# A change to a kernel

A Trainium2 kernel in raw Bass. Each change is traced through the code before it is run; then its result is given, and at the end why.

## The inputs

From the reference program:

~~~python
kernel_name = 'mk_decoder_postln_d4_seqx_r8_6c4b97'
~~~

The reference program's inputs, by name, type and shape:

~~~text
x: float32 [128, 64, 128]
ctx_1024: float32 [128, 64, 128]
itok_Bx1xSx1_0_63: int32 [128, 1, 64, 1]
mask_BxS2_ik0: int32 [128, 64]
L0_attn_wq: float32 [128, 128]
L0_attn_wk: float32 [128, 128]
L0_attn_wv: float32 [128, 128]
L0_attn_wo: float32 [128, 128]
L0_xattn_q_norm_w: float32 [8]
L0_xattn_k_norm_w: float32 [8]
L0_xattn_proj_w: float32 [128, 128]
L0_xattn_proj_b: float32 [128]
L0_ffn_router_weight: float32 [128, 8]
L0_ffn_w1: float32 [8, 128, 352]
L0_ffn_w2: float32 [8, 176, 128]
L1_attn_Wq: float32 [1024, 128]
L1_attn_Wk: float32 [256, 128]
L1_attn_Wv: float32 [256, 128]
L1_attn_Wo: float32 [128, 1024]
L1_xattn_Wq: float32 [128, 128]
L1_xattn_bq: float32 [128]
L1_xattn_Wk: float32 [128, 128]
L1_xattn_bk: float32 [128]
L1_xattn_Wv: float32 [128, 128]
L1_xattn_bv: float32 [128]
L1_xattn_Wo: float32 [128, 128]
L1_xattn_bo: float32 [128]
L1_ffn_in_proj_w: float32 [384, 128]
L1_ffn_in_proj_b: float32 [384]
L1_ffn_out_proj_w: float32 [128, 128]
L1_ffn_out_proj_b: float32 [128]
L1_ffn_ln1_g: float32 [128]
L1_ffn_ln1_b: float32 [128]
L1_ffn_ln2_g: float32 [128]
L1_ffn_ln2_b: float32 [128]
L1_ffn_w_group: float32 [128, 4]
L1_ffn_b_group: float32 [4]
L1_ffn_w_expert: float32 [4, 128, 2]
L1_ffn_b_expert: float32 [4, 2]
L1_ffn_w1: float32 [8, 128, 256]
L1_ffn_b1: float32 [8, 256]
L1_ffn_w2: float32 [8, 256, 128]
L1_ffn_b2: float32 [8, 128]
L2_attn_Wq: float32 [128, 128]
L2_attn_bq: float32 [128]
L2_attn_Wk: float32 [128, 128]
L2_attn_bk: float32 [128]
L2_attn_Wv: float32 [128, 128]
L2_attn_bv: float32 [128]
L2_attn_Wo: float32 [128, 128]
L2_attn_bo: float32 [128]
L2_xattn_Wq: float32 [128, 128]
L2_xattn_bq: float32 [128]
L2_xattn_Wk: float32 [128, 128]
L2_xattn_bk: float32 [128]
L2_xattn_Wv: float32 [128, 128]
L2_xattn_bv: float32 [128]
L2_xattn_Wo: float32 [128, 128]
L2_xattn_bo: float32 [128]
L2_ffn_ln_scale: float32 [128]
L2_ffn_ln_bias: float32 [128]
L2_ffn_attn_w: float32 [128, 128]
L2_ffn_attn_b: float32 [128]
L2_ffn_gate_w: float32 [8, 128]
L2_ffn_w1: float32 [8, 128, 512]
L2_ffn_b1: float32 [8, 512]
L2_ffn_w2: float32 [8, 512, 128]
L2_ffn_b2: float32 [8, 128]
L2_ffn_next_w: float32 [128, 128]
L2_ffn_next_b: float32 [128]
L3_attn_norm1_w: float32 [128]
L3_attn_Wx: float32 [128, 128]
L3_attn_Wy: float32 [128, 128]
L3_attn_conv_w: float32 [4, 128]
L3_attn_conv_b: float32 [128]
L3_attn_Wi: float32 [128, 128]
L3_attn_Wa: float32 [128, 128]
L3_attn_lam: float32 [128]
L3_attn_Wo: float32 [128, 128]
L3_attn_norm2_w: float32 [128]
L3_attn_Wg: float32 [128, 512]
L3_attn_Wu: float32 [128, 512]
L3_attn_Wd: float32 [512, 128]
L3_xattn_ln_q_w: float32 [128]
L3_xattn_ln_q_b: float32 [128]
L3_xattn_w_q: float32 [128, 128]
L3_xattn_b_q: float32 [128]
L3_xattn_ln_k_w: float32 [128]
L3_xattn_ln_k_b: float32 [128]
L3_xattn_w_k: float32 [128, 128]
L3_xattn_b_k: float32 [128]
L3_xattn_ln_v_w: float32 [128]
L3_xattn_ln_v_b: float32 [128]
L3_xattn_w_v: float32 [128, 128]
L3_xattn_b_v: float32 [128]
L3_xattn_ln_o_w: float32 [128]
L3_xattn_ln_o_b: float32 [128]
L3_xattn_w_o: float32 [128, 128]
L3_xattn_b_o: float32 [128]
L3_ffn_W_r: float32 [128, 128]
L3_ffn_W_k: float32 [128, 128]
L3_ffn_W_v: float32 [128, 128]
L3_ffn_mu_r: float32 [128]
L3_ffn_mu_k: float32 [128]
~~~

## The kernel

This version passes the check below. Parts that the changes do not touch are left out, as marked.

~~~python
from contextlib import ExitStack
import numpy as np
import concourse.bass as bass
from concourse import mybir
NB, SEQ, D = 128, 64, 128
HEADS, HD = 16, 8
P = 128
TOK = NB * SEQ
TILES = TOK // P
PAIRS = TILES // 2
BATCH = 512
NBATCH = TOK // BATCH
KVH, GD = 4, 64
HP, HQ = HEADS // 2, HEADS // 4
VW = 2 * HD + 2
# ... lines 16 to 20 left out
SQ = ["I", "IQ", "SWAP", "L0q", "L0qs", "L0k", "L0ks", "L0v", "L0o", "L0xo",
# ... lines 22 to 32 left out
        self.sem, self.base = ctx.enter_context(nc.semaphore(name)), 0
# ... lines 34 to 46 left out
def pace(eng, S):
    eng.sem_inc(S["paced"].sem, 1)
# ... lines 49 to 52 left out
    def sb(self, name, shape, dt=F32):
        return self.enter_context(self.nc.sbuf_tensor(f"{self.layer}_{name}", shape, dt))
    def pb(self, name, shape, dt=F32):
        return self.enter_context(self.nc.psum_tensor(f"{self.layer}_{name}", shape, dt))
class At:
    def __init__(self, i, c, n=TILES):
        self.i, self.c, self.n = i, c, n
        self.ok = i is not None or 0 <= c < n
        self.t = c if i is None else i * 4 + c
        self.par = c % 2
# ... lines 63 to 70 left out
def pipeline(eng, slot, ahead=3):
# ... lines 72 to 77 left out
    for c in range(first + 4 * turns, TILES + 6):
        slot(At(None, c))
def long_pipeline(eng, slot, drain):
# ... lines 81 to 86 left out
    for c in range(first + 4 * turns, TILES + drain):
        slot(At(None, c))
def build(nc, io, out):
    ctx = ExitStack()
    with ctx:
        S = Signals(ctx, nc)
        def sb(name, shape, dt=F32):
            return ctx.enter_context(nc.sbuf_tensor(name, shape, dt))
        def pb(name, shape, dt=F32):
            return ctx.enter_context(nc.psum_tensor(name, shape, dt))
        X = sb("X", [P, TILES, D])
        W = sb("W", [P, len(SQ), D])
# ... lines 99 to 105 left out
        maskk = sb("maskk", [P, TILES, SEQ], BF16)
        stat = sb("stat", [P, TILES, HEADS])
        stat2 = sb("stat2", [P, TILES, HEADS])
# ... lines 109 to 115 left out
        cellq = sb("cellq", [P, TILES], I32)
        ident = W[:, SQ.index("I"), :]
# ... lines 118 to 122 left out
        with nc.Block() as block:
# ... lines 124 to 132 left out
            def _(v):
# ... lines 134 to 137 left out
                nc.vector.tensor_copy(idb[:, :], ident)
# ... lines 139 to 142 left out
        def attention(L, q, k, v, o, qs=None, ks=None, gq=None, gqs=None, gk=None, gks=None, bq=None, bqs=None, bk=None, bks=None, bv=None, bo=None,
# ... lines 144 to 147 left out
            XR = mem.sb("XR", [P, 2, 2, D])
            XT = mem.sb("XT", [P, 2, 2 * P])
            CT = mem.sb("CT", [P, 2, 2 * P])
            CR = mem.sb("CR", [P, 2, 2 * P])
            CN = mem.sb("CN", [P, 2, 2, D])
            RA = mem.sb("RA", [P, 2, 2, 2 * P])
            MI = mem.sb("MI", [P, 2, 2 * P], I32)
            MF = mem.sb("MF", [P, 2, 2 * P])
# ... lines 156 to 168 stand in the diff
            rs = mem.sb("rs", [P, 2, 2, 2])
            st6o = mem.sb("st6o", [P, 2, 6])
            mvo = mem.sb("mvo", [P, 2, 2])
            rso = mem.sb("rso", [P, 2, 2])
            OL = mem.sb("OL", [P, 2, D])
            psS = mem.pb("psS", [P, 4, 2 * HQ, SEQ])
# ... lines 175 to 181 stand in the diff
            turn_c = cross and norm is not None
            raw = cross and norm != "ln"
            zero = zeros[:, 0:1]
            heads4 = lambda ap: ap.rearrange("p (r b) k -> p r b k", r=4)
            def made(eng, name, n):
                if after(n):
                    eng.wait_ge(S[name].sem, S[name].base + n)
            with nc.Block() as block:
                @block.vector
                def _(dv):
                    nc.vector.memset(VB[:, :, :, :, :], 0.0).then_inc(S["zeroed"].sem, 1)
                    nc.vector.memset(KB[:, 0, :, :, :], 0.0)
                    dv.wait_ge(S["zeroed"].sem, S["zeroed"].base + 1)
                    nc.vector.memset(VB[0:64, :, :, :, 2 * HD:2 * HD + 1], 1.0)
                    nc.vector.memset(VB[64:128, :, :, :, 2 * HD + 1:VW], 1.0)
# ... lines 197 to 203 left out
            if bv is not None and not ln_o:
                with nc.Block() as block:
                    @block.vector
                    def _(dv):
                        nc.vector.tensor_scalar(colb[:, 0, :], ident, 0.0, bv, ALU.mult, ALU.add).then_inc(S["prep"].sem, 1)
                        dv.wait_ge(S["prep_pe"].sem, S["prep_pe"].base + 1)
                        nc.vector.tensor_tensor(rowx[:, 0, :], psJ, bo, ALU.add)
                    @block.tensor
                    def _(pe):
                        pe.wait_ge(S["prep"].sem, S["prep"].base + 1)
                        nc.tensor.matmul(psJ, colb[:, 0, :], o, start=True, stop=True).then_inc(S["prep_pe"].sem, 1)
# ... lines 215 to 225 left out
            def reached(T, n, last):
                return n if T.i is not None else min(n, last)
            heads = lambda ap: ap.rearrange("p t (h d) -> p (t h) d", d=HD)
            drain = 5 + e
            with nc.Block() as block:
                @block.sync
                def _(sp):
                    def slot(T):
# ... lines 234 to 241 left out
                        if turn_c and R_.ok:
                            made(sp, "ctx_normed", R_.p - 1)
                            pace(sp, S)
                            sp.dma_start(CS[:, R_.u, :, :], io["ctx"][bass.ds(R_.p * 256, 256), :].rearrange("(t p) d -> p t d", p=P)).then_inc(parity_sem("rows_in", R_), 16)
                        if keymask and N.ok:
                            made(sp, "mask_used", N.p - 1)
                            pace(sp, S)
                            sp.dma_start(MI[:, N.u, :], io["mask"][bass.ds(N.p * 256, 256)].partition_broadcast(P)).then_inc(parity_sem("mask_in", N), 16)
                        if raw and N.ok:
                            made(sp, "f_v", N.p - 1)
                            pace(sp, S)
# ... lines 253 to 255 left out
                def _(g):
# ... lines 257 to 264 left out
                    def slot(T):
# ... lines 266 to 273 left out
                        if F.par == 1 and F.ok:
                            made(g, "stats", F.t + 1)
# ... lines 276 to 302 left out
                        if A.par == 0 and A.ok and bias_row is not None:
                            made(g, "res", 2 * (A.p - 1))
# ... lines 305 to 307 left out
                def _(pe):
                    def fill_tx(M):
                        made(pe, "xs", M.p + 1)
                        made(pe, "o_tc" if turn_c else "o_q", M.p + 1 if turn_c else M.p)
                        for a in range(2):
                            m = nc.tensor.transpose(psF[:, a * P:a * P + P], XS[:, M.u, a, :], ident)
                        m.then_inc(S["f_tx"].sem, 1)
                    def fill_tc(M):
                        made(pe, "ctx_normed", M.p + 1)
                        made(pe, "o_q", M.p)
                        for a in range(2):
                            m = nc.tensor.transpose(psF[:, a * P:a * P + P], CN[:, M.u, a, :], ident)
# ... lines 320 to 325 left out
                    def fill_v(T):
                        made(pe, "o_k", reached(T, T.p + 2, PAIRS))
# ... lines 328 to 335 left out
                    def scores(T):
# ... lines 337 to 344 left out
                        else:
                            pace(pe, S)
# ... lines 347 to 358 left out
                    def slot(T):
# ... lines 360 to 369 left out
                            made(pe, "o_v", K.p)
                            if K.i is None and K.c == 0:
                                made(pe, "o_k", 1)
                            fill_projection(K, XT, q, qs, "f_q")
                        A = T - 1
# ... lines 375 to 380 stand in the diff
                                    b = hb * 4 + j
                                    m = nc.tensor.transpose(psP[:, hb, j, :], PR[:, A.par, 2 * b:2 * b + 2, :].rearrange("p h k -> p (h k)"), ident)
                                m.then_inc(S[turned].sem, 1)
                        A = T - 2
                        if A.ok:
# ... lines 386 to 396 stand in the diff
                            if turn_c:
                                fill_tc(M)
                            else:
                                fill_tx(M)
                        if T.par == 0 and T.ok:
                            fill_v(T)
                        A = T - 3 - e
                        if A.ok:
                            made(pe, "o_ready" if ln_o else "normed", A.t + 1)
# ... lines 406 to 411 stand in the diff
                        if A.ok:
                            made(pe, "ot", A.t + 1)
                            made(pe, "pt_b", reached(T, T.t, TILES))
                            made(pe, "res", A.t)
                            nc.tensor.matmul(psJ, OT[:, A.par, :], o, start=True, stop=True).then_inc(S["proj"].sem, 1)
                    long_pipeline(pe, slot, drain)
                @block.scalar
                def _(act):
                    def rows_of_x(M):
                        made(act, "f_tx", M.p + 1)
                        made(act, "f_q" if cross else "f_v", M.p - 1)
                        nc.scalar.activation(XT[:, M.u, :], psF[:, 0:256], ACT.Copy).then_inc(S["o_tx"].sem, 1)
                    def slot(T):
                        A = T - 4 - e
                        if A.ok:
                            made(act, "o_turned", A.t + 1)
                            made(act, "proj", A.t - 1)
                            nc.scalar.activation(OT[:, A.par, :], psOT, ACT.Copy).then_inc(S["ot"].sem, 1)
# ... lines 430 to 437 left out
                            made(act, "scores", 2 * K.p - 2)
                            nc.scalar.activation(QT[:, K.u, :], psF[:, 0:256], ACT.Identity, bias=bq if bq is not None else zero).then_inc(S["o_q"].sem, 1)
                        A = T - 1
                        if A.ok:
                            made(act, "pv", A.t - 1)
# ... lines 443 to 448 stand in the diff
                            for a in range(2):
                                m = nc.scalar.activation(VB[64 * a:64 * a + 64, T.u, :, :, a * HD:(a + 1) * HD].rearrange("p s b d -> p (s b) d"),
                                                         psF[64 * a:64 * a + 64, 0:256].rearrange("p (b d) -> p b d", d=HD), ACT.Copy)
                            m.then_inc(S["o_v"].sem, 1)
                        M = T + 3
                        if T.par == 1 and M.ok:
                            if turn_c:
                                made(act, "f_tc", M.p + 1)
                                made(act, "f_k" if raw else "f_v", M.p - 1)
                                nc.scalar.activation(CT[:, M.u, :], psF[:, 0:256], ACT.Copy).then_inc(S["o_tc"].sem, 1)
# ... lines 459 to 467 left out
                def _(dv):
# ... lines 469 to 478 left out
                    def slot(T):
# ... lines 480 to 490 left out
                                nc.vector.scalar_tensor_tensor(KT[:, N.u, :], psF[:, 0:256], bk, MF[:, N.u, :], ALU.add, ALU.mult).then_inc(S["o_k"].sem, 1)
                        if T.par == 1 and K.ok and qs is not None:
                            rope_parts(K, "f_q", "o_q", (part(gq, bq), part(gqs, bqs)), cq, 1, "q_roped")
                        if T.ok:
                            made(dv, "maxed", T.t + 1)
# ... lines 496 to 504 stand in the diff
                            if bias_row is not None:
                                made(dv, "xres", J.p + 1)
                            made(dv, "out_rows", J.p - 1)
                            res = XR[:, J.u, J.par, :] if bias_row is not None else xrow(J.t)
                            nc.vector.tensor_tensor(RB[:, J.u, J.par, :], psJ, res, ALU.add).then_inc(S["res"].sem, 1)
                        if A.ok:
                            made(dv, "recip", A.t + 1)
                            made(dv, "o_ready" if ln_o else "o_turned", A.t - 1)
                            nc.vector.tensor_tensor(ON[:, A.par, :].rearrange("p (b h d) -> p b h d", h=2, d=HD),
                                                    o3[:, :, 0:2 * HD].rearrange("p b (h d) -> p b h d", h=2),
                                                    rden[:, A.par].unsqueeze(3).to_broadcast([P, HP, 2, HD]), ALU.mult).then_inc(S["normed"].sem, 1)
                        if J.ok:
                            made(dv, "res", J.t + 1)
                            nc.vector.bn_stats(st6[:, J.par, :], RB[:, J.u, J.par, :]).then_inc(S["bn"].sem, 1)
                        if ln_o and A.ok:
                            made(dv, "normed", A.t + 1)
                            nc.vector.tensor_tensor(ON[:, A.par, :], ON[:, A.par, :], rowx[:, 1, :], ALU.add).then_inc(S["o_sum"].sem, 1)
                        if J.ok:
                            made(dv, "bn", J.t + 1)
                            pace(nc.vector, S)
                            nc.vector.bn_aggr(mv[:, J.u, J.par, :], st6[:, J.par, :]).then_inc(S["stats"].sem, 1)
# ... lines 526 to 529 left out
                        if ln_o and B.ok:
                            made(dv, "o_rstd", B.t + 1)
                            made(dv, "o_turned", B.t - 1)
                            nc.vector.tensor_scalar(OL[:, B.par, :], ON[:, B.par, :], mvo[:, B.par, 0:1], rso[:, B.par, 1:2], ALU.subtract, ALU.mult).then_inc(S["o_ready"].sem, 1)
                        if ln_o and A.ok:
                            made(dv, "o_bn", A.t + 1)
                            pace(nc.vector, S)
# ... lines 537 to 549 left out
                            m.then_inc(S["out_rows"].sem, 1)
                        M = T + 3
                        if T.par == 1 and M.ok and keymask:
                            parity_wait(dv, "mask_in", M, 16)
                            nc.vector.tensor_scalar(MF[:, M.u, :], MI[:, M.u, :], 0.0, None, ALU.not_equal).then_inc(S["mask_used"].sem, 1)
# ... lines 555 to 561 stand in the diff
            S.advance(dict.fromkeys(("xres",), PAIRS), bias_row is not None)
            S.advance(dict(mask_used=PAIRS, mask_in0=8 * PAIRS, mask_in1=8 * PAIRS), keymask)
            S.advance(dict(ctx_in0=8 * PAIRS, ctx_in1=8 * PAIRS), raw)
            S.advance(dict(rows_in0=8 * PAIRS, rows_in1=8 * PAIRS, ctx_normed=PAIRS, f_tc=PAIRS, o_tc=PAIRS), turn_c)
            S.advance(dict(x_centred=PAIRS), norm == "ln")
            S.advance(dict(unscaled=2 * TILES), affine is not None)
            S.advance(dict(ctx_centred=PAIRS), norm == "ln" and cross)
            S.advance(dict.fromkeys(("o_sum", "o_bn", "o_stats", "o_eps", "o_rstd", "o_ready"), TILES), ln_o)
# ... lines 570 to 576 left out
        def key_masks(which):
            mem = Memory(nc, "masks_" + which)
            MK = mem.sb("MK", [P, TILES * SEQ // 4], I32)
            KEEP = mem.sb("KEEP", [P, TILES * SEQ // 4])
            n = 4
            w = TILES // n
# ... lines 583 to 616 left out
        def source_stats(norm):
            n = 8
            w = TILES // n
# ... lines 620 to 622 left out
            bn = mem.sb("bn", [P, w, 6])
            with nc.Block() as block:
# ... lines 625 to 631 left out
                def _(dv):
                    k = 0
                    for r in range(n):
                        for src_, st in ((X[:, r * w:(r + 1) * w, :], stat), (chunk[:, r % 2, :, :], stat2)):
# ... lines 636 to 645 left out
                            else:
                                for j in range(w):
                                    m = nc.vector.bn_stats(bn[:, j, :], src_[:, j, :])
                                m.then_inc(S["squared"].sem, 1)
                                dv.wait_ge(S["squared"].sem, S["squared"].base + k)
                                for j in range(w):
                                    m = nc.vector.bn_aggr(dst[:, j, 0:2], bn[:, j, :])
# ... lines 653 to 678 left out
        def fold_norms():
# ... lines 680 to 683 left out
            with nc.Block() as block:
                @block.vector
                def _(dv):
                    for n, (w, g_, _, _) in enumerate(mats):
                        nc.vector.tensor_scalar(wp[:, n, :], Wm(w), C(g_), None, ALU.mult)
                    for n, b in enumerate(("L3av", "L3ao", "L3bv")):
                        dst = colb[:, n, :] if n < 2 else bvb[:, :]
                        m = nc.vector.tensor_scalar(dst, ident, 0.0, C(b), ALU.mult, ALU.add)
# ... lines 692 to 698 left out
                def _(pe):
# ... lines 700 to 703 left out
                    nc.tensor.matmul(psF[:, 128:256], bvb[:, :], ident, start=False, stop=True)
# ... lines 705 to 728 left out
        def packed_experts(L, NCH, W1, W2, XS, XT, SG, G, ACC, st, ag, rt, psX, psY, psG, psO, gate3, G3S, G3T, SEL):
            with nc.Block() as block:
# ... lines 731 to 742 left out
                def _(pe):
                    def turn_rows(B):
# ... lines 745 to 747 left out
                        for j in range(TB):
                            m = nc.tensor.transpose(psX[:, j * P:(j + 1) * P], XS[:, B.u, j, :], ident)
                        m.then_inc(S["turned"].sem, 1)
                    def turn_gates(B):
                        pe.wait_ge(S["xt_out"].sem, S["xt_out"].base + B.b + 1)
                        for j in range(TB):
                            m = nc.tensor.transpose(psX[0:24, j * P:(j + 1) * P], G3S[:, B.u, j, :], ident)
                        m.then_inc(S["gt_turned"].sem, 1)
                    def slot(B):
# ... lines 757 to 759 left out
                        for c in range(NCH + 1):
# ... lines 761 to 770 left out
                            if c:
# ... lines 772 to 777 left out
                                for j in range(TB):
                                    m = nc.tensor.matmul(psO[:, j, :], G[:, gb, 0, j * P:(j + 1) * P], W2[:, k, :], start=k == 0 and j == 0, stop=k == NCH - 1, skip_group_check=True)
# ... lines 780 to 786 left out
                def _(act):
                    def rows(B):
                        act.wait_ge(S["turned"].sem, S["turned"].base + B.b + 1)
                        nc.scalar.activation(XT[:, B.u, :], psX[:, :], ACT.Copy).then_inc(S["xt_out"].sem, 1)
                    def gates(B):
                        act.wait_ge(S["gt_turned"].sem, S["gt_turned"].base + B.b + 1)
                        nc.scalar.activation(G3T[0:24, B.u, :], psX[0:24, :], ACT.Copy).then_inc(S["gt_out"].sem, 1)
# ... lines 794 to 810 left out
                def _(dv):
                    def slot(B):
                        A = B - 1
                        if B.ok:
                            for c in range(NCH):
# ... lines 816 to 824 left out
                                if c == 0 and A.ok:
# ... lines 826 to 828 left out
                                    nc.vector.tensor_tensor(ACC[:, A.u], psO[:, :, :], X[:, A.tiles(), :], ALU.add).then_inc(S["o_added"].sem, 1)
# ... lines 830 to 833 left out
                        elif A.ok:
                            dv.wait_ge(S["o_done"].sem, S["o_done"].base + A.b * NCH + NCH)
                            dv.wait_ge(S["out_rows"].sem, S["out_rows"].base + A.b - 1)
                            nc.vector.tensor_tensor(ACC[:, A.u], psO[:, :, :], X[:, A.tiles(), :], ALU.add).then_inc(S["o_added"].sem, 1)
# ... lines 838 to 841 left out
            S.advance(dict.fromkeys(("xs", "turned", "xt_out", "gt_turned", "gt_out", "o_added", "bn", "stats", "var_eps", "rstd", "out_rows"), NBATCH))
            S.advance(dict.fromkeys(("hidden", "hidden2", "silu", "product", "g_ready", "o_done"), NBATCH * NCH))
        def moe(L, ne, fc, fw, gated, w1, w2, extra, XO=None):
# ... lines 845 to 852 left out
            LG = mem.sb("LG", [P, TILES, 16])
            gate = mem.sb("gate", [P, TILES, ne])
# ... lines 855 to 862 left out
            t1, t2, t3, t4 = (mem.sb(f"t{n}", [P, TILES, 8]) for n in range(4))
            psX = mem.pb("psX", [P, BATCH])
            psY = mem.pb("psY", [P, 2, 2, BATCH])
            if gated:
                psG = mem.pb("psG", [P, 2, BATCH])
                psO = mem.pb("psO", [P, TB, D])
                psL = psO
                gate3 = mem.sb("gate3", [P, TILES, 3, ne])
                G3S, G3T = mem.sb("G3S", [P, 2, TB, 3 * ne]), mem.sb("G3T", [P, 2, BATCH], BF16)
                SEL32, SEL = mem.sb("SEL32", [P, NCH, P]), mem.sb("SEL", [P, NCH, P], BF16)
                part = mem.sb("part", [P, TILES, ne], BF16)
            else:
                psL = mem.pb("psL", [P, TB, 128])
                psO = mem.pb("psO", [P, 2, TB, D])
# ... lines 877 to 895 left out
            with nc.Block() as block:
# ... lines 897 to 904 left out
                def _(pe):
                    def slot(B):
# ... lines 907 to 909 left out
                        for j in range(TB):
                            m = nc.tensor.transpose(psX[:, j * P:(j + 1) * P], XS[:, B.u, j, :], ident)
# ... lines 912 to 920 left out
                def _(act):
                    def slot(B):
# ... lines 923 to 925 left out
                        nc.scalar.activation(XT[:, B.u, :], psX[:, :], ACT.Copy).then_inc(S["xt_out"].sem, 1)
# ... lines 927 to 938 left out
            T_ = [P, TILES]
            with nc.Block() as block:
                cnt = [0]
                @block.vector
                def _(dv):
# ... lines 944 to 947 left out
                    b3 = lambda ap, n: ap.unsqueeze(2).to_broadcast([P, TILES, n])
# ... lines 949 to 1004 left out
            if gated:
                packed_experts(L, NCH, W1, W2, XS, XT, SG, G, ACC, st, ag, rt, psX, psY, psG, psO, gate3, G3S, G3T, SEL)
                mem.close()
                return
            with nc.Block() as block:
                @block.gpsimd
                def _(g):
                    def slot(B):
# ... lines 1013 to 1021 left out
                        if A.ok:
                            if not gated:
                                g.wait_ge(S["stats"].sem, S["stats"].base + 2 * A.b + 1)
# ... lines 1025 to 1028 left out
                            g.wait_ge(S["stats"].sem, S["stats"].base + k * A.b + k)
# ... lines 1030 to 1036 left out
                def _(pe):
                    def products(B, m):
# ... lines 1039 to 1043 left out
                        for j in range(TB):
                            for c in range(fc):
                                i_ = nc.tensor.matmul(psO[:, ob, j, :], G[:, m % 2, c, j * P:(j + 1) * P], W2[:, m, c, :], start=c == 0, stop=c == fc - 1)
                        i_.then_inc(S["o_done"].sem, 1)
                    def turn_rows(B):
# ... lines 1049 to 1051 left out
                        for j in range(TB):
                            i_ = nc.tensor.transpose(psX[:, j * P:(j + 1) * P], XS[:, B.u, j, :], ident)
                        i_.then_inc(S["turned"].sem, 1)
                    def slot(B):
                        if B.c == 0 and B.i is None:
                            turn_rows(B)
                        for m in range(ne):
# ... lines 1059 to 1072 left out
                            if m == ne - 1 and not gated:
                                if after(B.b):
                                    pe.wait_ge(S["gt_out"].sem, S["gt_out"].base + B.b)
                                for j in range(TB):
                                    i_ = nc.tensor.transpose(psL[0:ne, j, :], GS[:, B.u, j, :], ident)
# ... lines 1078 to 1081 left out
                        if not gated:
                            pe.wait_ge(S["gt_out"].sem, S["gt_out"].base + B.b + 1)
                            pe.wait_ge(S["o_added"].sem, S["o_added"].base + B.b * (ne + 1) + ne - 1)
                            for j in range(TB):
                                i_ = nc.tensor.matmul(psO[:, B.u, j, :], GT[:, B.u, j * P:(j + 1) * P], B2[:, :], start=True, stop=True)
# ... lines 1087 to 1089 left out
                def _(act):
                    def rows(B):
                        act.wait_ge(S["turned"].sem, S["turned"].base + B.b + 1)
                        nc.scalar.activation(XT[:, B.u, :], psX[:, :], ACT.Copy).then_inc(S["xt_out"].sem, 1)
                    def slot(B):
# ... lines 1095 to 1111 left out
                        if not gated:
# ... lines 1113 to 1115 left out
                            nc.scalar.activation(GT[:, B.u, :], psL[0:ne, :, :].rearrange("p t k -> p (t k)"), ACT.Copy).then_inc(S["gt_out"].sem, 1)
                    batches(act, slot, 0, 1)
                @block.vector
                def _(dv):
                    def slot(B):
                        if B.ok:
# ... lines 1122 to 1135 left out
                            if not gated:
# ... lines 1137 to 1139 left out
                                nc.vector.tensor_tensor(ACC[:, B.u], ACC[:, B.u], psO[:, B.u], ALU.add).then_inc(S["o_added"].sem, 1)
                                dv.wait_ge(S["o_added"].sem, S["o_added"].base + e + 1)
                            stats(B, 0)
                        else:
                            tail(B - 1)
                    def add(B, m):
# ... lines 1146 to 1153 left out
                        for j in range(TB):
                            t_ = bass.ds(B.b * TB + j, 1)
                            base_ = X[:, t_, :].rearrange("p a d -> p (a d)") if m == 0 else ACC[:, B.u, j, :]
                            i_ = nc.vector.scalar_tensor_tensor(ACC[:, B.u, j, :], psO[:, ob, j, :], gate[:, t_, m:m + 1].rearrange("p a e -> p (a e)"), base_, ALU.mult, ALU.add)
                        i_.then_inc(S["o_added"].sem, 1)
                    def stats(B, second):
# ... lines 1160 to 1165 left out
                        i_.then_inc(S["bn"].sem, 1)
                        dv.wait_ge(S["bn"].sem, S["bn"].base + n + 1)
                        pace(nc.vector, S)
                        for j in range(TB):
                            i_ = nc.vector.bn_aggr(ag[:, B.u, j, :], st[:, B.u, j, :])
                        i_.then_inc(S["stats"].sem, 1)
                    def tail(A):
                        if not A.ok:
                            return
                        if not gated:
# ... lines 1176 to 1185 left out
                            stats(A, 1)
# ... lines 1187 to 1198 left out
            S.advance(dict.fromkeys(("bn", "stats", "var_eps", "rstd"), k * NBATCH))
# ... lines 1200 to 1202 left out
        def row_stats(B, src, st, ag):
            for j in range(TB):
                m = nc.vector.bn_stats(st[:, B.u, j, :], src[:, B.u, j, :])
            m.then_inc(S["bn"].sem, 1)
            nc.vector.wait_ge(S["bn"].sem, S["bn"].base + B.b + 1)
            pace(nc.vector, S)
            for j in range(TB):
                m = nc.vector.bn_aggr(ag[:, B.u, j, :], st[:, B.u, j, :])
            m.then_inc(S["stats"].sem, 1)
        def row_root(B, ag, rt):
            nc.gpsimd.wait_ge(S["stats"].sem, S["stats"].base + B.b + 1)
# ... lines 1214 to 1242 left out
        def expert_blocks():
# ... lines 1244 to 1261 left out
            with nc.Block() as block:
# ... lines 1263 to 1291 left out
                def _(pe):
                    def slot(B):
                        A = B - 1
                        if B.ok:
# ... lines 1296 to 1298 left out
                            for j in range(TB):
                                nc.tensor.transpose(ps[:, B.u, 0, j * P:(j + 1) * P], XS[:, B.u, j, :], ident)
                            pe.wait_ge(S["xn"].sem, S["xn"].base + B.b + 1)
                            for j in range(TB):
                                m = nc.tensor.transpose(ps[:, B.u, 1, j * P:(j + 1) * P], XN[:, B.u, j, :], ident)
# ... lines 1304 to 1315 left out
                        if B.ok:
                            pe.wait_ge(S["xa"].sem, S["xa"].base + B.b + 1)
                            pe.wait_ge((S["w_in0"] if B.u == 0 else S["w_in1"]).sem, (S["w_in0"] if B.u == 0 else S["w_in1"]).base + 48 * (B.e + 1))
                            for c in range(FC):
# ... lines 1320 to 1322 left out
                                if c == 1 and A.ok:
                                    pe.wait_ge(S["next_out"].sem, S["next_out"].base + A.b + 1)
                                    for j in range(TB):
                                        m = nc.tensor.transpose(ps[:, A.u, 2, j * P:(j + 1) * P], F[:, A.u, j * P:(j + 1) * P], ident)
                                    m.then_inc(S["back"].sem, 1)
                        elif A.ok:
                            pe.wait_ge(S["next_out"].sem, S["next_out"].base + A.b + 1)
                            for j in range(TB):
                                m = nc.tensor.transpose(ps[:, A.u, 2, j * P:(j + 1) * P], F[:, A.u, j * P:(j + 1) * P], ident)
# ... lines 1332 to 1350 left out
                def _(dv):
                    def slot(B):
# ... lines 1353 to 1362 left out
                        if N.ok:
# ... lines 1364 to 1369 left out
                            pace(nc.vector, S)
# ... lines 1371 to 1373 left out
                        if A.ok:
# ... lines 1375 to 1377 left out
                            nc.vector.tensor_tensor(RB[:, A.u], ps[:, A.u, 2, :].rearrange("p (t d) -> p t d", d=D), X[:, A.rows, :], ALU.add).then_inc(S["res"].sem, 1)
                            dv.wait_ge(S["res"].sem, S["res"].base + A.b + 1)
# ... lines 1380 to 1391 left out
            S.advance(dict.fromkeys(("expert", "xs", "in_bn", "in_stats", "in_eps", "in_rstd", "xn", "turned", "xnt_out", "attn", "expert_out", "next", "xa",
                                     "next_out", "back", "xt_out", "res", "bn", "stats", "var_eps", "rstd", "out_rows"), NBATCH))
            S.advance(dict(hidden=FC * NBATCH, gelu=FC * NBATCH, w_in0=24 * NBATCH, w_in1=24 * NBATCH))
            mem.close()
        def channel_mix():
# ... lines 1397 to 1402 left out
            XR, XK = mem.sb("XR", [P, 2, BATCH]), mem.sb("XK", [P, 2, BATCH])
# ... lines 1404 to 1414 left out
            with nc.Block() as block:
# ... lines 1416 to 1429 left out
                def _(pe):
                    def slot(B):
                        A = B - 1
                        if B.ok:
# ... lines 1434 to 1436 left out
                            for j in range(TB):
                                m = nc.tensor.transpose(ps[:, B.u, 0, j * P:(j + 1) * P], XS[:, B.u, j, :], ident)
# ... lines 1439 to 1453 left out
                def _(act):
                    def slot(B):
                        A = B - 1
                        if B.ok:
                            act.wait_ge(S["turned"].sem, S["turned"].base + B.b + 1)
                            nc.scalar.activation(XP[:, B.u, :, 1:SEQ + 1], seqs(ps[:, B.u, 0, :]), ACT.Copy).then_inc(S["xt_out"].sem, 1)
                            act.wait_ge(S["xt_out"].sem, S["xt_out"].base + B.b + 1)
                            nc.scalar.activation(seqs(T1[:, B.u, :]), XP[:, B.u, :, 0:SEQ], ACT.Copy, scale=mu1[:, 1:2])
                            nc.scalar.activation(seqs(T2[:, B.u, :]), XP[:, B.u, :, 0:SEQ], ACT.Copy, scale=mu1[:, 0:1]).then_inc(S["prev"].sem, 1)
# ... lines 1463 to 1466 left out
                def _(dv):
                    def slot(B):
# ... lines 1469 to 1482 left out
                        if A.ok:
                            dv.wait_ge(S["next"].sem, S["next"].base + A.b + 1)
                            nc.vector.tensor_tensor(RB[:, A.u], RB[:, A.u], X[:, A.rows, :], ALU.add).then_inc(S["res"].sem, 1)
                            dv.wait_ge(S["res"].sem, S["res"].base + A.b + 1)
# ... lines 1487 to 1489 left out
            S.advance(dict.fromkeys(("xs", "turned", "attn", "hidden", "gelu", "next", "next_out", "ka", "xr", "xk", "prev", "back", "xt_out", "res",
                                     "bn", "stats", "var_eps", "rstd", "out_rows"), NBATCH))
            mem.close()
        def recurrent_block():
# ... lines 1494 to 1540 left out
            with nc.Block() as block:
                @block.gpsimd
                def _(g):
# ... lines 1544 to 1548 left out
                    def slot(B):
# ... lines 1550 to 1554 left out
                        if N.ok:
# ... lines 1556 to 1559 left out
                            pace(g, S)
                            nc.gpsimd.tensor_tensor(SQR[:, N.u], X[:, N.rows, :], X[:, N.rows, :], ALU.mult).then_inc(S["squares"].sem, 1)
                            root(N, ms, S["means"], S["in_eps"], S["in_rstd"])
                        if A.ok:
                            g.wait_ge(S["un"].sem, S["un"].base + A.b + 1)
                            pace(g, S)
# ... lines 1566 to 1575 left out
                def _(pe):
                    def turn(B, bank, src, ready, done):
                        pe.wait_ge(ready.sem, ready.base + B.b + 1)
                        for j in range(TB):
                            m = nc.tensor.transpose(ps[:, B.u, bank, j * P:(j + 1) * P], src[:, B.u, j, :], ident)
# ... lines 1581 to 1622 left out
                def _(act):
# ... lines 1624 to 1628 left out
                    def slot(B):
                        A = B - 1
                        if B.ok:
                            act.wait_ge(S["turned"].sem, S["turned"].base + B.b + 1)
                            nc.scalar.activation(XT[:, B.u, :], ps[:, B.u, 0, :], ACT.Copy, scale=nw[:, 0:1]).then_inc(S["xt_out"].sem, 1)
                            act.wait_ge(S["yb"].sem, S["yb"].base + B.b + 1)
                            nc.scalar.activation(YB[:, B.u, :], ps[:, B.u, 2, :], ACT.Gelu_apprx_tanh).then_inc(S["yb_out"].sem, 1)
                        if A.ok:
                            act.wait_ge(S["turned2"].sem, S["turned2"].base + A.b + 1)
                            nc.scalar.activation(XT[:, A.u, :], ps[:, A.u, 2, :], ACT.Copy, scale=nw[:, 1:2]).then_inc(S["u_out"].sem, 1)
# ... lines 1639 to 1650 left out
                def _(dv):
# ... lines 1652 to 1663 left out
                    def slot(B):
# ... lines 1665 to 1706 left out
                        if A.ok:
                            dv.wait_ge(S["back"].sem, S["back"].base + A.b + 1)
                            dv.wait_ge(S["h1_x"].sem, S["h1_x"].base + A.b + 1)
                            nc.vector.tensor_tensor(RB[:, A.u], ps[:, A.u, 3, :].rearrange("p (t d) -> p t d", d=D), H1[:, A.u], ALU.add).then_inc(S["res"].sem, 1)
                            dv.wait_ge(S["res"].sem, S["res"].base + A.b + 1)
# ... lines 1712 to 1725 left out
            S.advance(dict.fromkeys(("squares", "squares2", "means", "means2", "in_eps", "in_rstd", "h_eps", "h_rstd", "un", "h1_x", "gates_out", "ix", "xn", "turned",
                                     "hy", "mix", "xt_out", "xb", "yb", "turned2", "u_out", "gates", "back", "yb_out", "a_out", "floored", "m_root", "h1",
                                     "a_squared", "one_less", "cut", "res", "b_out", "scanned", "bn", "stats", "var_eps", "rstd", "out_rows"), NBATCH))
            S.advance(dict(conv=5 * NBATCH, hidden=FC * NBATCH, gelu=FC * NBATCH, gg=FC * NBATCH))
            mem.close()
        def grouped_attention():
            QC = HEADS // 2
# ... lines 1733 to 1739 left out
            PR, PT = mem.sb("PR", [P, 2, HEADS, SEQ]), mem.sb("PT", [P, QC, P])
# ... lines 1741 to 1744 left out
            psP, psO = mem.pb("psP", [P, 2, 4, P]), mem.pb("psO", [P, 2, 4, P])
            psJ = psO[:, 0, 0, :]
            psH = psO.rearrange("p r c (e d) -> p r (c e) d", d=GD)
# ... lines 1748 to 1770 left out
            def copy_out(eng, N, n):
# ... lines 1772 to 1785 left out
                else:
                    if after(2 * N.p - 2):
                        eng.wait_ge(S["pv"].sem, S["pv"].base + 2 * N.p - 2)
                    dst, src = VT[:, N.u, :, :, :].rearrange("p s c d -> p (s c d)"), bank
                if act:
                    nc.scalar.activation(dst, src, ACT.Copy).then_inc(S["out_a"].sem, 1)
# ... lines 1792 to 1799 left out
            with nc.Block() as block:
                @block.gpsimd
                def _(g):
                    def slot(T):
# ... lines 1804 to 1808 left out
                        if A.ok:
                            g.wait_ge(S["stats"].sem, S["stats"].base + A.t + 1)
# ... lines 1811 to 1817 left out
                def _(pe):
                    def fill(N, n):
# ... lines 1820 to 1822 left out
                        if kind == "x":
                            pe.wait_ge(S["xs"].sem, S["xs"].base + N.p + 1)
                            for a in range(2):
                                m = nc.tensor.transpose(bank[:, a * P:a * P + P], XS[:, N.u, a, :], ident)
# ... lines 1827 to 1842 left out
                    def slot(T):
                        A = T - 1
                        if A.ok:
                            pe.wait_ge(S["probs"].sem, S["probs"].base + A.t + 1)
                            for hb, free, done in ((0, S["ot_a"], S["turned_a"]), (1, S["ot_b"], S["turned_b"])):
                                if after(A.t):
                                    pe.wait_ge(free.sem, free.base + A.t)
                                for j in range(4):
                                    b = hb * 4 + j
                                    m = nc.tensor.transpose(psP[:, hb, j, :], PR[:, A.par, 2 * b:2 * b + 2, :].rearrange("p h k -> p (h k)"), ident)
# ... lines 1853 to 1872 left out
                        if A.ok:
                            pe.wait_ge(S["pt_a"].sem, S["pt_a"].base + A.t + 1)
                            pe.wait_ge(S["pt_b"].sem, S["pt_b"].base + A.t + 1)
                            if after(A.t):
                                pe.wait_ge(S["res"].sem, S["res"].base + A.t)
# ... lines 1878 to 1884 left out
                            m.then_inc(S["pv"].sem, 1)
                        fills(T, 1)
                        if A.ok:
                            pe.wait_ge(S["normed"].sem, S["normed"].base + A.t + 1)
# ... lines 1889 to 1893 left out
                        if A.ok:
# ... lines 1895 to 1898 left out
                            m.then_inc(S["proj"].sem, 1)
                    pipeline(pe, slot, 2)
                @block.scalar
                def _(act):
                    def slot(T):
                        A = T - 1
                        if A.ok:
                            act.wait_ge(S["turned_a"].sem, S["turned_a"].base + A.t + 1)
                            if after(A.t):
                                act.wait_ge(S["pv"].sem, S["pv"].base + A.t)
                            nc.scalar.activation(PT[:, 0:4, :], psP[:, 0], ACT.Copy).then_inc(S["pt_a"].sem, 1)
                            act.wait_ge(S["turned_b"].sem, S["turned_b"].base + A.t + 1)
                            nc.scalar.activation(PT[:, 4:8, :], psP[:, 1], ACT.Copy).then_inc(S["pt_b"].sem, 1)
# ... lines 1912 to 1916 left out
                        if A.ok:
                            act.wait_ge(S["o_turned_a"].sem, S["o_turned_a"].base + A.t + 1)
                            if after(A.t):
                                act.wait_ge(S["proj"].sem, S["proj"].base + A.t)
                            nc.scalar.activation(OT[:, 0:4, :], psP[:, 0], ACT.Copy).then_inc(S["ot_a"].sem, 1)
# ... lines 1922 to 1924 left out
                def _(dv):
                    def slot(T):
# ... lines 1927 to 1937 left out
                        if A.ok:
                            dv.wait_ge(S["pv"].sem, S["pv"].base + A.t + 1)
                            dv.wait_ge(S["recip"].sem, S["recip"].base + A.t + 1)
                            if after(A.t):
                                dv.wait_ge(S["o_turned_b"].sem, S["o_turned_b"].base + A.t)
                            nc.vector.tensor_tensor(ON[:, :, :].rearrange("p c (r d) -> p r c d", d=GD), psH,
                                                    rden[:, A.par, 1, :].rearrange("p (c r) -> p r c", r=2).unsqueeze(3).to_broadcast([P, 2, QC, GD]), ALU.mult).then_inc(S["normed"].sem, 1)
                        copies(dv, T, 1)
                        if A.ok:
                            dv.wait_ge(S["o_turned_b"].sem, S["o_turned_b"].base + A.t + 1)
                            if after(A.t):
                                dv.wait_ge(S["proj"].sem, S["proj"].base + A.t)
                            nc.vector.tensor_copy(OT[:, 4:8, :], psP[:, 1]).then_inc(S["ot_b"].sem, 1)
                        copies(dv, T, 2)
                        if T.ok:
                            dv.wait_ge(S["probs"].sem, S["probs"].base + T.t + 1)
                            if after(T.t - 1):
                                dv.wait_ge(S["normed"].sem, S["normed"].base + T.t - 1)
                            nc.vector.tensor_reduce(rden[:, T.par, 0, :], PR[:, T.par], AX, ALU.add).then_inc(S["summed"].sem, 1)
                            dv.wait_ge(S["summed"].sem, S["summed"].base + T.t + 1)
                            nc.vector.reciprocal(rden[:, T.par, 1, :], rden[:, T.par, 0, :]).then_inc(S["recip"].sem, 1)
# ... lines 1959 to 1962 left out
                        if A.ok:
                            dv.wait_ge(S["proj"].sem, S["proj"].base + A.t + 1)
                            if after(A.t - 1):
                                dv.wait_ge(S["out_rows"].sem, S["out_rows"].base + A.t - 1)
                            nc.vector.tensor_tensor(RB[:, A.par, :], psJ, X[:, bass.ds(A.t, 1), :].rearrange("p a d -> p (a d)"), ALU.add).then_inc(S["res"].sem, 1)
                            dv.wait_ge(S["res"].sem, S["res"].base + A.t + 1)
                            nc.vector.bn_stats(st[:, A.par, :], RB[:, A.par, :]).then_inc(S["bn"].sem, 1)
                            dv.wait_ge(S["bn"].sem, S["bn"].base + A.t + 1)
                            pace(nc.vector, S)
                            nc.vector.bn_aggr(ag[:, A.par, :], st[:, A.par, :]).then_inc(S["stats"].sem, 1)
# ... lines 1973 to 2029 left out
def kernel(**inputs):
# ... lines 2031 to 2033 left out
    T = lambda n: a[n].T
# ... lines 2035 to 2094 left out
    res = run_bass_kernel_spmd(nc, [{"in_" + n: v for n, v in arrays.items()}], core_ids=[0])
    return res.results[0]["out"].reshape(NB, SEQ, D)
~~~

## The check

Each version is built for the chip and then run in the instruction-level simulator with its race detector on. The run must end, and the outputs must be finite and agree with the reference within bounds. A version can fail by a data race, a semaphore race, a deadlock, NaN or inf, wrong values, a read of memory that it has not written, or a refusal by the build. The simulator fills memory that was never written with NaN and refuses most reads of bytes that still belong to an earlier tile. The race detector takes semaphore waits and drains, with what follows from them, as order. Queue order serves between TensorE's matmuls and transposes, except in the row-tile case below; on another engine it does not order a compute instruction's write after an earlier compute instruction's read, whatever the distance. It also counts as data races, when nothing orders them, two engines on one PSUM bank and 32-partition quadrant, reads included; two matmuls from different row tiles of one tiling mode into one bank and quadrant; and two Pool instructions in which different Q7 cores both read or both write the same 16 partitions, the cores being counted from each operand's start partition. A wait on an engine's compute instruction covers its earlier compute instructions. Most reads of SBUF or PSUM bytes last written under another tensor's name are refused, padding included.

## Change 1, to the kernel above

~~~diff
--- before.py
+++ after.py
@@ -156,13 +156,14 @@
             QT = mem.sb("QT", [P, 2, 2 * P])
             KT = mem.sb("KT", [P, 2, 2 * P])
             KB = mem.sb("KB", [P, 2, HQ, 4, SEQ])
-            VB = mem.sb("VB", [P, 2, 4, HP, VW])
+            VB = mem.sb("VB", [P, 2, 4, HP, 32])
             PR = mem.sb("PR", [P, 2, HEADS, SEQ])
             PT = mem.sb("PT", [P, 2, HP, P])
             mx = mem.sb("mx", [P, 2, HEADS])
             rden = mem.sb("rden", [P, 2, HP, 2])
             ON = mem.sb("ON", [P, 2, D])
             OT = mem.sb("OT", [P, 2, P])
+            OV = mem.sb("OV", [P, 2, 2 * P])
             RB = mem.sb("RB", [P, 2, 2, D])
             st6 = mem.sb("st6", [P, 2, 6])
             mv = mem.sb("mv", [P, 2, 2, 2])
@@ -175,7 +176,7 @@
             psP = mem.pb("psP", [P, 2, 4, P])
             psF = mem.pb("psF", [P, 512])
             psB = mem.pb("psB", [P, 512])
-            psO, psOT, psJ = psB[:, 0:HP * VW], psP[:, 0, 0, :], psP[:, 1, 0, :]
+            psV, psOT, psJ, psO = psB[:, 0:2 * P], psP[:, 0, 0, :], psP[:, 1, 0, :], psP[:, 1, 1:3, :]
             psSH = psS[:, :, 0:HQ, :]
             scale = HD ** -0.5
             e = 1 if ln_o else 0
@@ -375,6 +376,8 @@
                         if A.ok:
                             made(pe, "probs", A.t + 1)
                             for hb, freed, read, n, turned in ((0, "pt_a", "ot", A.t - 2 - e, "turned_a"), (1, "pt_b", "res", A.t - 3 - e, "turned_b")):
+                                if hb:
+                                    made(pe, "normed", A.t - 1)
                                 made(pe, freed, A.t)
                                 made(pe, read, n)
                                 for j in range(4):
@@ -386,11 +389,13 @@
                             made(pe, "pt_a", A.t + 1)
                             made(pe, "pt_b", A.t + 1)
                             made(pe, "o_v", A.p + 1)
-                            made(pe, "normed", A.t)
-                            for b in range(HP):
-                                for s in range(2):
-                                    m = nc.tensor.matmul(psO[64 * s:64 * s + 64, b * VW:(b + 1) * VW], PT[:, A.par, b, 64 * s:64 * s + 64],
-                                                         VB[:, A.u, 2 * A.par + s, b, :], start=True, stop=True)
+                            made(pe, "ov", A.t)
+                            pace(pe, S)
+                            for n in range(4):
+                                for j in range(4):
+                                    b, s = n // 2 * 4 + j, n % 2
+                                    m = nc.tensor.matmul(psV[32 * j:32 * j + 32, n * SEQ:(n + 1) * SEQ], VB[:, A.u, 2 * A.par + s, b, :],
+                                                         PT[:, A.par, b, 64 * s:64 * s + 64], start=True, stop=True)
                             m.then_inc(S["pv"].sem, 1)
                         M = T + 3
                         if T.par == 1 and M.ok:
@@ -406,6 +411,14 @@
                             made(pe, "pt_a", reached(T, T.t, TILES))
                             made(pe, "ot", A.t)
                             nc.tensor.transpose(psOT, (OL if ln_o else ON)[:, A.par, :], ident).then_inc(S["o_turned"].sem, 1)
+                        A = T - 2
+                        if A.ok:
+                            made(pe, "ov", A.t + 1)
+                            made(pe, "pt_b", reached(T, T.t, TILES))
+                            made(pe, "normed", A.t)
+                            for n in range(2):
+                                m = nc.tensor.transpose(psO[:, n, :], OV[:, A.par, n * P:(n + 1) * P], ident)
+                            m.then_inc(S["o_rows"].sem, 1)
                         if T.par == 1 and M.ok and turn_c:
                             fill_tx(M)
                         A = T - 4 - e
@@ -443,6 +456,11 @@
                             for hb, turned, done in ((0, "turned_a", "pt_a"), (1, "turned_b", "pt_b")):
                                 made(act, turned, A.t + 1)
                                 nc.scalar.activation(PT[:, A.par, 4 * hb:4 * hb + 4, :], psP[:, hb], ACT.Copy).then_inc(S[done].sem, 1)
+                        A = T - 2
+                        if A.ok:
+                            made(act, "pv", A.t + 1)
+                            made(act, "o_rows", A.t - 1)
+                            nc.scalar.activation(OV[:, A.par, :], psV, ACT.Copy).then_inc(S["ov"].sem, 1)
                         if T.par == 0 and T.ok:
                             made(act, "f_v", T.p + 1)
                             made(act, "pv", 2 * (T.p - 1))
@@ -496,9 +514,9 @@
                             made(dv, "turned_b", T.t - 1)
                             nc.vector.tensor_tensor(heads4(PR[:, T.par]), psSH, heads4(mx[:, T.par, :].unsqueeze(2)).to_broadcast([P, 4, HQ, SEQ]), ALU.subtract).then_inc(S["shifted"].sem, 1)
                         A, J = T - 2, T - 4 - e
-                        o3 = psO.rearrange("p (b c) -> p b c", c=VW)
-                        if A.ok:
-                            made(dv, "pv", A.t + 1)
+                        o3 = psO.rearrange("p g (j c) -> p (g j) c", c=32)
+                        if A.ok:
+                            made(dv, "o_rows", A.t + 1)
                             nc.vector.reciprocal(rden[:, A.par], o3[:, :, 2 * HD:VW]).then_inc(S["recip"].sem, 1)
                         if J.ok:
                             made(dv, "proj", J.t + 1)
@@ -555,7 +573,7 @@
                     long_pipeline(dv, slot, drain)
             S.advance(dict.fromkeys(("xs", "rstd", "var_eps", "out_rows", "f_tx", "f_k", "f_q", "f_v", "o_tx", "o_k", "o_q", "o_v"), PAIRS))
             S.advance(dict.fromkeys(("scores", "shifted", "maxed", "probs", "pt_a", "pt_b", "turned_a", "turned_b", "pv", "normed",
-                                     "recip", "ot", "o_turned", "proj", "res", "bn", "stats"), TILES))
+                                     "recip", "ot", "ov", "o_rows", "o_turned", "proj", "res", "bn", "stats"), TILES))
             S.advance(dict(keys_in0=8 * HQ * PAIRS, keys_in1=8 * HQ * PAIRS))
             S.advance(dict.fromkeys(("q_roped",), PAIRS), qs is not None)
             S.advance(dict.fromkeys(("k_roped",), PAIRS), ks is not None)
~~~

### Trace

1. Hunks in order.
- `VB` widens from `VW` = 18 to 32 columns.
- New SBUF tile `OV` [P, 2, 256].
- `psV` = `psB[:, 0:256]` takes the PV matmuls; `psO` moves to `psP[:, 1, 1:3, :]`, the bank of `psJ` and of the `hb` = 1 transposes.
- PE: new wait `normed >= A.t - 1` before the `hb` = 1 transposes.
- PE: PV matmuls swap operands; wait `normed` becomes `ov >= A.t`; a `pace` is added.
- PE: two new transposes `OV` to `psO`, signal `o_rows`.
- ACT: new copy `psV` to `OV`, signal `ov`.
- DVE: `o3` regrouped by 32; `reciprocal` waits on `o_rows` instead of `pv`.
- `S.advance` gains `ov` and `o_rows` by TILES = 64.

2. Shapes and values. Stationary `VB[..., b, :]` is [128, 32], moving `PT` slice is [128, 64], output is [32, 64] at partition 32j. For j = 3 the start is 96, one of the positions 0/32/64/96 in the Trainium skill's "TensorE: Matmul & The Clock Gate". All 16 matmuls use K = 128, so they share one row tile. n = 0: b = 0..3, s = 0, columns 0:64. n = 1: b = 0..3, s = 1, columns 64:128. n = 2, 3: b = 4..7, columns 128:256. Each has `start=True, stop=True`, so nothing accumulates, and all 128 x 256 elements are written. The transpose of `OV[:, par, g*128:(g+1)*128]` gives partition 64s + query and column 32j + c, which `"p g (j c) -> p (g j) c"` reads as b = 4g + j, the old layout. Columns 18:32 of `VB` are zeroed by `memset(VB[:, :, :, :, :], 0.0)`. `psP[:, 1]` is 512 fp32, one bank; PSUM use is unchanged. SBUF grows by 64 x 14 x 4 + 2048 = 5632 bytes; the total cannot be formed from the printed lines. The data path is right.

3. Slot order in slot T = t, e = 0.
- PE: scores(t) (position left out), transposes of t-1, PV of t-2, fills, `psOT` transpose of t-3, new `psO` transposes of t-2, `psJ` matmul of t-4.
- ACT: `OT` copy of t-4, `PT` copies of t-1, `OV` copy of t-2.
- DVE: shift of t, `reciprocal` of t-2, residual add of t-4, `ON` multiply of t-2.

4. `psV` and `OV`. PV of tile A waits `ov >= A.t`, the copy of A-1 out of `psV`. The copy waits `pv >= A.t + 1`. Its write of `OV[:, A.par]` waits `o_rows >= A.t - 1`, the transposes of A-2 that read the same parity. The transposes wait `ov >= A.t + 1`. Tile 0: `ov >= 0`, then `pv >= 1`, `ov >= 1`. Tile 63: `ov >= 63`, `pv >= 64`, `o_rows >= 62`. Both directions are ordered. Whether hidden code uses `psB[:, 144:256]` is left out.

5. PE writes into bank `psP[:, 1]` against earlier readers.
- `hb` = 1 transposes of A = t-1: readers are the ACT copy of t-2 (`pt_b >= A.t`), the residual add of t-5 (`res >= A.t - 3` = t-4) and DVE reads of `psO` for t-3. The new wait `normed >= A.t - 1` = t-2 counts tile t-3, and `normed` follows that tile's `reciprocal`. Closed by the added line.
- `psO` transposes of A = t-2: `pt_b >= t` counts the copy of t-1; `normed >= A.t` = t-2 counts t-3. At the tail `reached` caps at 64.
- ACT's copy of `psP[:, 1]` for tile t follows `turned_b`, which follows `normed >= t-1` and `res >= t-3`, so ACT and DVE do not meet there.

6. The remaining pair: is the `psJ` matmul ordered with DVE's reads of `psO` in the same slot? `psJ` = `psP[:, 1, 0, :]` is columns 0:128 of the bank, `psO` is columns 128:384, both on all four quadrants. The Trainium skill's "PSUM — Partial Sum Buffer" states that two engines on one bank and quadrant collide even at different addresses, and the check counts that as a race. Before the change `psO` lay in `psB`, so the pair did not exist.

7. Slot t = 4, A = 2, J = 0, e = 0.
- PE issues the transposes of tile 2, `o_rows` becomes 3. It then waits `ot >= 1`, `pt_b >= 4`, `res >= 0` and issues `nc.tensor.matmul(psJ, OT[:, A.par, :], o, ...)`.
- DVE waits `o_rows >= 3` and issues `nc.vector.reciprocal(rden[:, A.par], o3[:, :, 2 * HD:VW])`, a read of that bank.
- Reciprocal after matmul? Its wait covers PE instructions up to the transposes, which precede the matmul. `made(dv, "proj", J.t + 1)` stands after the `reciprocal`. The earlier waits, `maxed` of tile 4 and `turned_b >= 3`, reach PE instructions earlier in slot 4 or before; the last `proj` wait was for the previous J, none here.
- Matmul after reciprocal? `ot >= 1` is ACT's first copy of slot 4, behind `o_turned >= 1` from PE slot 3. `pt_b >= 4` follows `turned_b >= 4`, behind `normed >= 2` (tile 1). The PE waits earlier in the slot give `normed >= 2`, `probs >= 4`, `ov >= 3`. None reaches `recip` = 3.
The two accesses are unordered, and both are released by the same transposes.

8. Middle trip t = 30: matmul of tile 26 waits `res >= 26` (tile 25, DVE slot 29), `normed >= 28` (tile 27); the reciprocal of tile 28 waits `o_rows >= 29`. The same gap. With e = 1, J = t-5 and the gap begins at t = 5. It lasts to t = 65, with e = 0 the reciprocal of tile 63 against the matmul of tile 61. The `ON` multiply is safe: it follows the `proj` wait on DVE, and the next PE write to the bank waits on `normed`.

9. Deadlock? PE slot t needs `ov` of t-2 from ACT slot t, which needs `turned_b` of t-1 and `pv` of t-2, both earlier in PE slot t; ACT's `QT` copy ahead of them waits on `f_q`, filled before the transposes. `normed >= t-2` comes from DVE slot t-1, which needs `o_rows` and `proj` from PE slot t-1. ACT's wait on `f_v` now sits behind the `OV` copy, and PE issues `fill_v` after PV with no need of it. DVE's earlier items in slot t are partly left out; the printed ones need `turned_b` from PE slot t-1, scores and `f_q`. No printed cycle appears.

10. Semaphores. `ov` and `o_rows` each have one incrementing engine, one increment per tile, 64 in all, matching `S.advance`. How `Signals` creates new names is left out; no printed line waits on `paced`.

11. Weighing. Values, initialisation and slot reuse close in steps 2, 4 and 5. Steps 6 to 8 leave a TensorE write and a VectorE read on bank `psP[:, 1]` with no wait between them, on every tile from slot 4 + e of the first attention layer, independent of schedule. The forecast is a data race, a PSUM bank conflict between the `psJ` matmul and the `reciprocal` over `o3`.

Verdict before the run: it fails with a data race (chance of passing: 4 in 100).

### Result

The version failed with a data race.

~~~text
PsumBankConflict: PSUM bank conflict (core 0): DVE READ(L0a_psP) and the earlier PE WRITE(L0a_psP) both use PSUM bank 5, partitions 0-31, and nothing orders them: the earlier instruction is PE instruction #255 and engine DVE is only synchronized with PE instructions through #254.
Prior Instruction I-708 :  PE Matmult wait:S[pt_b]>=4 out=[dt.float32@L0a_psP_set+512:[[1024, 128], [1, 128]]] in=[dt.float32@W_set+1024:[[5632, 128], [1, 128]], dt.float32@L0a_OT_set:[[256, 128], [1, 128]]] start_tensor_calc=True stop_tensor_calc=True tile_size=(128, 128) tile_position=(0, 0)  update:S[proj]++1
Current Instruction I-2539 : DVE Reciprocal wait:S[o_rows]>=3 out=[dt.float32@L0a_rden_set:[[32, 128], [1, 16]]] in=[dt.float32@L0a_psP_set+656:[[1024, 128], [32, 8], [1, 2]]]  update:S[recip]++1
~~~

## Trying a fix

Step 6 names this pair and step 7 its slot: PE #255 is the `psJ` matmul raising `proj`, behind `pt_b` >= 4; the DVE `Reciprocal` waits only `o_rows` >= 3, which covers PE through #254. Both touch bank 5. The reciprocal needs the `proj` wait that stands just after it.

~~~diff
--- before.py
+++ after.py
@@ -516,9 +516,10 @@
                         A, J = T - 2, T - 4 - e
                         o3 = psO.rearrange("p g (j c) -> p (g j) c", c=32)
+                        if J.ok:
+                            made(dv, "proj", J.t + 1)
                         if A.ok:
                             made(dv, "o_rows", A.t + 1)
                             nc.vector.reciprocal(rden[:, A.par], o3[:, :, 2 * HD:VW]).then_inc(S["recip"].sem, 1)
                         if J.ok:
-                            made(dv, "proj", J.t + 1)
                             if bias_row is not None:
                                 made(dv, "xres", J.p + 1)
~~~

The matmul of J now precedes both DVE reads of `psO` in the slot, and the next PE write to that bank waits on `normed`. Before J starts there is no such matmul. No new cycle is expected: DVE already waited for this `proj` before `normed`, and no printed PE wait names `recip`. Counts and space are unchanged. What remains is the tail with e = 1, which rests partly on left-out lines, and faults hidden behind the first. Chance of passing: 85 in 100.

The patched version passed the check.

The run confirms that waiting on `proj` before the `reciprocal` closes the race; the patched version was not run on a chip. It cures the fault and keeps the whole change. It gives up the freedom of the `reciprocal` to run before the `psJ` matmul. A PE wait on `recip` for the tile of T - 2 before that matmul looks possible too, but was not run.

## Why change 1 failed

The rule comes from the check and from the Trainium skill's "PSUM — Partial Sum Buffer": two engines on one bank and quadrant collide even at different columns. By that page a chip is harmed if the two overlap: a `PSUM_COLLISION` error and wrong reads (not run on a chip). In the original kernel the `reciprocal` read `psB`, a different bank from `psJ`, so it needed no order against that matmul.

The trace in hindsight. The forecast was right. Steps 6 and 7 decided it, and they hold. Steps 3, 4, 9 and 10 rested partly on left-out lines: the position of scores, other use of `psB[:, 144:256]`, DVE's earlier items, and how `Signals` works; step 2 left the SBUF total unformed. The failing run shows that the kernel built, and the patched version, which only moves a DVE wait, settles values and deadlock for its own order in the simulator. The trace named no second fault, and none showed.

To carry over. When a change moves a PSUM view into a bank that another view already occupies, list every access to that bank, reads included, and check that any two accesses by different engines that share a 32-partition quadrant are ordered, in either direction, by semaphore waits or by what follows from them, even where the columns are disjoint.
